# A change to a kernel

A Trainium2 kernel in raw Bass. Each change is traced through the code before it is run; then its result is given, and at the end why.

## The kernel

This version passes the check below. Parts that the changes do not touch are left out, as marked.

~~~python
import math
from contextlib import ExitStack
import concourse.bass as bass
from concourse import mybir
F32, F16, I32, U32 = mybir.dt.float32, mybir.dt.float16, mybir.dt.int32, mybir.dt.uint32
ALU = mybir.AluOpType
ACT = mybir.ActivationFunctionType
AX = mybir.AxisListType
P = 128
RSQRT_SEED = 0x5F3759DF
def product(shape):
    r = 1
    for n in shape:
        r *= n
    return r
def carve(region, at, shape, dt):
    size = 2 if dt == F16 else 4
    end = at + product(shape) * size
    v = region[:, at // 4:(end + 3) // 4]
    if dt != F32:
        v = v.bitcast(dt)
    if len(shape) > 1:
        names = [f"d{n}" for n in range(len(shape))]
        v = v.rearrange(f"p ({' '.join(names)}) -> p {' '.join(names)}", **dict(zip(names[1:], shape[1:])))
    return v, end
# ... lines 26 to 28 left out
        self.full32, at = carve(region, at, [2, D], F32)
        self.rows, at = carve(region, at, [2, 2 * D], F16)
        self.xT, at = carve(region, at, [2, 2 * D // P, P], F16)
        self.end = at
        self.var = sem(f"ln{n}_variance")
        self.full = sem(f"ln{n}_normed")
        self.rstd = sem(f"rstd{n % 2}")
        self.before = n // 2 * tiles
# ... lines 37 to 40 left out
class Moe:
    pass
def slots_of_tiles(rows, experts, tiles):
    return (rows + experts * (tiles * P - 1)) // (tiles * P)
def build(nc, x, ctx_t, wq, wk, wv, scale_q, scale_k, wo, bo, rw0, w_in0, b_in0, w_out0, b_out0,
          cw1_t, cw2_t, cb, rw1_t, rb1, w1_t, b1, w2_t, b2, out):
    T, D = x.shape
    DC = D // P
    NT = T // P
    NB = 2
    L = ctx_t.shape[1] // NB
    DH = scale_q.shape[0]
    HE = wq.shape[1]
    NH = HE // DH
    NP = NH // 2
    PW = 2 * L
    NS = NH * L
    KC = math.ceil(NS / P)
    E = rw0.shape[1]
    H0, H1 = b_in0.shape[1] * P // E, b1.shape[1] * P // E
    TILES = (2, 1)
    NSLOTS = [slots_of_tiles(2 * T, E, a) for a in TILES]
    NQS = [a * n for a, n in zip(TILES, NSLOTS)]
    LAG = 2
    WS = 64.0
    PS = 1024.0
    LN_EPS, RMS_EPS = 1e-5, 1e-6
    CH = 1024
    NEG = -3.0e38
    VW_FIRST = 12
    VW_STEP = 4
    with ExitStack() as ctx:
        def sb(name, shape, dt):
            return ctx.enter_context(nc.sbuf_tensor(name, shape, dt))
        sems = {}
        def sem(name):
            if name not in sems:
                sems[name] = ctx.enter_context(nc.semaphore(name))
            return sems[name]
        W1R = sb("w1_region", [P, 16384], F32)
        W2R = sb("w2_region", [P, 16384], F32)
        WBR = sb("wb_region", [P, 8192], F32)
        X = sb("x_res", [P, NT, D], F32)
        SLR = sb("slot_region", [P, 4096], F32)
        STG = sb("staging", [P, 2, CH], F32)
        w1s, _ = carve(W1R, 0, [E * 2 * DC * H1], F16)
        w2s, _ = carve(W2R, 0, [E * 2 * (H1 // P) * D], F16)
        wb_in, at = carve(WBR, 0, [E * 2 * DC * H0], F16)
        wb_out, at = carve(WBR, at, [E * 2 * (H0 // P) * D], F16)
        PSUM = ctx.enter_context(nc.psum_tensor("banks", [P, 8, 512], F32))
        bank = [PSUM[:, i, :] for i in range(8)]
        def half(k, n):
            return bank[k][:, 256 * n:256 * n + 256].bitcast(F16).rearrange("p (a b) -> p a b", b=P)
        zt, at = carve(W1R, 0, [NP, NB, 2 * P + PW], F32)
        pb2, at = carve(W1R, at, [KC * P], F32)
        vwf, at = carve(W1R, at, [4, D], F32)
# ... lines 97 to 99 left out
        ctx_s, at = carve(W1R, ln1.end, [DC, NB * L], F32)
        cw2, at = carve(W1R, at, [DC, D], F32)
        cmb, at = carve(W1R, at, [DC, NB, P], F32)
        cmean, at = carve(W1R, at, [DC, NB], F32)
        cb_s, at = carve(W1R, at, [NB, D], F32)
        route0, _ = carve(W1R, ln1.end, [1600], F32)
        assert at <= 65536
        wk_s, at = carve(WBR, 0, [DC, HE], F32)
        wv_s, at = carve(WBR, at, [DC, HE], F32)
        wo_s, at = carve(WBR, at, [NP, D], F32)
        assert at <= 32768
        wq_h, at = carve(W2R, 0, [DC, HE], F16)
        wq_l, at = carve(W2R, at, [DC, HE], F16)
        kbh, at = carve(W2R, at, [NP, NB, 2, L], F16)
        kbl, at = carve(W2R, at, [NP, NB, 2, L], F16)
        vw, at = carve(W2R, at, [NB, KC, 2, D], F16)
        qsq, at = carve(W2R, at, [NP, P], F32)
        pb01, at = carve(W2R, at, [2, KC * P], F32)
        qh, at = carve(W2R, at, [NP, P], F16)
        ql, at = carve(W2R, at, [NP, P], F16)
        pth_at = at
        pth, at = carve(W2R, at, [KC, P], F16)
        ptl, at = carve(W2R, at, [KC, P], F16)
        bo_row, at = carve(W2R, at, [D], F32)
        ident_f, at = carve(W2R, at, [P], F32)
        heads2, at = carve(W2R, at, [P], F32)
# ... lines 126 to 131 left out
        before = sb("before", [P, P], F32)
# ... lines 133 to 148 left out
        mxs = heads[:, 0:NH]
# ... lines 150 to 158 left out
        rows_dram = [nc.dram_tensor("normed_rows", [T, 2 * D], F16).ap(),
                     nc.dram_tensor("gated_rows", [T, ROW1 // 2], U32).ap()]
        y_dram = nc.dram_tensor("sorted_y", [NQS[0] * P, D], F32).ap()
# ... lines 162 to 167 left out
        PRE = len(chunks)
        per = DC * H0
# ... lines 170 to 174 left out
        B_CH = len(chunks)
        per = DC * H1
# ... lines 177 to 184 left out
        NCH = len(chunks)
        A_CH = 16
        LATE = 2 * (per // CH)
        WITH_SLOTS = range(PRE + A_CH, NCH - LATE)
        def by_pool(k):
            return k < WITH_SLOTS.start and k % 2 == 0
        def scaled(k):
            return sum(by_pool(n) for n in range(k + 1))
        spare, _ = carve(W2R, (E - 2) * 2 * CH * 4, [2, CH], F32)
        RINGED = range(PRE + A_CH + 2, NCH - LATE - 2)
        def raw(k):
            return spare[:, k % 2, :] if k in RINGED and k % 4 >= 2 else STG[:, k % 2, :]
        def staged(k):
            hi = chunks[k][1]
            v = raw(k)[:, 0:product(hi.shape[1:])]
            if len(hi.shape) == 3:
                v = v.rearrange("p (a b) -> p a b", a=hi.shape[1])
            return v
        moes = []
        for layer, (H, wa, wb, b_s) in enumerate(((H0, wb_in, wb_out, b_in0_s), (H1, w1s, w2s, b1_s))):
# ... lines 205 to 208 left out
            m.RING, m.AHEAD, m.YB = ((3, 2, 3), (8, 4, 4))[layer]
            m.rows, at = carve(SLR, 0, [m.RING, m.A, (2 * D, ROW1)[layer]], F16)
            m.xT, at = carve(SLR, at, [2, 2 * DC, m.SW], F16)
            m.y, at = carve(SLR, at, [m.YB, m.A, D], F32)
# ... lines 213 to 217 left out
            else:
                m.hh, at = carve(WBR, 0, [2, m.HC, m.SW], F16)
                m.hl, at = carve(WBR, at, [2, m.HC, m.SW], F16)
                m.g, at = carve(WBR, at, [2, m.HC, m.SW], F32)
                assert at <= 24576
                m.b2, _ = carve(WBR, 24576, [E * D], F32)
            moes.append(m)
        w_slot = STG[:, :, :].rearrange("p a b -> p (a b)").bitcast(F16).rearrange("p (s n) -> p s n", n=H1)
        NG_BUF = 3
        yg, at = carve(WBR, 0, [NG_BUF, 2, D], F32)
        ln2 = LayerNorm(2, sem, WBR, at, half(0, 0), D, NT)
        ln3 = LayerNorm(3, sem, WBR, ln2.end, half(1, 0), D, NT)
        onehot1, at = carve(SLR, 0, [2 * NT, P], F16)
        route1, at = carve(SLR, at, [1700], F32)
        second, at = carve(SLR, at, [NQS[1]], F32)
        slot_gates, at = carve(SLR, at, [NQS[1]], F32)
        assert ln3.end <= 24576 and at <= 16384
        token_gates = gates[:, :, :].rearrange("p c t -> p (c t)").rearrange("p (t c) -> p t c", c=2)
        behind = route1[:, 1040:1040 + NQS[1]]
        routes = [route0, route1]
        onehots = [onehot0, onehot1]
        GP = 4
        groups = [(a, min(a + GP, KC)) for a in range(0, KC, GP)]
        NG = len(groups)
        score_banks = PSUM[:, 3:6, 0:6 * L].rearrange("p b (h k) -> p b h k", k=L)
        SSQ = bank[5][:, 320:320 + NH]
        LOG = [bank[5][:, 400:400 + E]] * 2
        LOG1 = [bank[4][:, 400:400 + E], bank[5][:, 400:400 + E]]
        q_ps = PSUM[:, 1:3, :].rearrange("p b (j t) -> p (b j) t", t=P)
        o_ps = bank[0][:, 0:D]
        c_ps = [bank[6][:, 0:D], bank[7][:, 0:D]]
        FULL = NP // 3
        LAST = slice(FULL * 6, NH)
        def slot_columns(m, j):
            return bank[7 * (j % 2)].bitcast(F16)[:, 0:2 * DC * m.SW].rearrange("p (c t) -> p c t", t=m.SW)
        def slot_banks(m, j):
            b = 5 if m.A == 2 else 5 + j % 2
            return PSUM[:, b:b + m.A, 0:D]
        def hidden(m, j):
            b = 1 + 2 * (j % 2)
            return PSUM[:, b:b + 2, :].rearrange("p b (c t) -> p (b c) t", t=m.SW)[:, 0:m.HC, :]
        def made(layer, n):
            return layer * NSLOTS[0] + n
        def up_done(layer, n):
            return (sem("half_up"), 2 * n) if layer else (sem("slot_h"), n)
        def gathered(layer, j):
            k = j % moes[layer].RING
            first = TILES[0] * len(range(k, NSLOTS[0], moes[0].RING)) if layer and k < moes[0].RING else 0
            return sem(f"rows_gathered{k}"), 16 * (first + TILES[layer] * (j // moes[layer].RING + 1))
        block = ctx.enter_context(nc.Block())
        @block.sync
        def _(sp):
            def load(dst, src, name):
                sp.dma_start(dst, src).then_inc(sem(name), 16)
            def stage(k):
                if k in RINGED:
                    if k < RINGED.start + 2:
                        sp.wait_ge(sem("attn_done"), NT)
                    else:
                        sp.wait_ge(sem(f"chunk_lo{k % 2}"), k // 2 - 1)
                elif k >= 2:
                    sp.wait_ge(sem(f"chunk_lo{k % 2}"), k // 2)
                    if k == RINGED.stop:
                        sp.wait_ge(sem(f"chunk_lo{1 - k % 2}"), k // 2)
                loaded = sem(f"chunk_loaded{k % 4}")
                src = chunks[k][0]
                if src is None:
                    n = DC * E
                    for layer, w in enumerate((rw0, rw1_t)):
                        sp.dma_start(STG[:, k % 2, layer * n:(layer + 1) * n].rearrange("p (c e) -> p c e", c=DC),
                                     w.rearrange("(c p) e -> p c e", p=P)).then_inc(
                            loaded if layer else sem("router_loaded"), 16)
                    return
                dst = raw(k)[:, 0:product(src.shape[1:])]
                if len(src.shape) == 3:
                    dst = dst.rearrange("p (a b) -> p a b", a=src.shape[1])
                sp.dma_start(dst, src).then_inc(loaded, 16)
            load(ctx_s, ctx_t.rearrange("(c p) n -> p c n", p=P), "ctx_loaded")
# ... lines 296 to 320 left out
            def keep_rows(o, i):
                sp.wait_ge(o.lo, i + 1)
                kept = rows_v[0][i] if o.n == 1 else rows_v[1][i, :, 0:D].bitcast(F16)
                sp.dma_start(kept, o.rows[:, i % 2, :]).then_inc(sem(f"rows_kept{o.n}_{i % 2}"), 16)
            stage(PRE)
            stage(PRE + 1)
# ... lines 327 to 330 left out
            def keep_y(j):
                sp.wait_ge(sem("y_ready"), j + 1)
                sp.dma_start(yv[j], moes[0].y[:, j % moes[0].YB]).then_inc(sem(f"y_kept0_{j % moes[0].YB}"), 16)
# ... lines 334 to 356 left out
        def _(pool):
            g = nc.gpsimd
            chain = [0]
            def link(ins):
                chain[0] += 1
                ins.then_inc(sem("pool_chain"), 1)
                pool.wait_ge(sem("pool_chain"), chain[0])
            link(g.memset(neghalf[:, :], -0.5))
            link(g.memset(heads2, 0.0))
            link(g.memset(heads2[0:DH, 0:DH], 1.0))
            g.memset(heads2[DH:P, DH:P], 1.0).then_inc(sem("heads_ready"), 1)
            pool.wait_ge(sem("heads_ready"), 1)
            g.memset(zt, 0.0).then_inc(sem("zt_zeroed"), 1)
# ... lines 370 to 389 left out
            g.iota(iota_r[:, :], pattern=[[1, P]], base=0, channel_multiplier=0,
                   allow_small_or_imprecise_dtypes=True).then_inc(sem("consts_ready"), 1)
            def split_lo(k):
                pool.wait_ge(sem("chunk_scaled"), scaled(k))
                g.tensor_tensor(chunks[k][2], staged(k), chunks[k][1], ALU.subtract).then_inc(sem(f"chunk_lo{k % 2}"), 1)
            def vw_lo(n):
                pool.wait_ge(sem("vw_hi"), n + 1)
                g.tensor_tensor(vw[:, n // KC, n % KC, 1, :], vwf[:, n % 4, :], vw[:, n // KC, n % KC, 0, :],
                                ALU.subtract).then_inc(sem("vw_ready"), 1)
            def rstd(o, i):
                pool.wait_ge(o.var, i + 1)
                if i >= 2:
                    pool.wait_ge(o.full, i - 1)
                r = rv[:, o.n, i % 2, :]
                link(g.tensor_tensor(r[:, 0:1], mv[:, o.n, i % 2, 1:2], neghalf[:, :], ALU.pow))
                g.tensor_scalar(r[:, 1:2], mv[:, o.n, i % 2, 0:1], r[:, 0:1], -1.0, ALU.mult, ALU.mult).then_inc(o.rstd, 1)
            def rstd_both(a, b):
                for o, i in ((ln2, a), (ln3, b)):
                    pool.wait_ge(o.var, i + 1)
                    if i >= 2:
                        pool.wait_ge(o.full, i - 1)
                at2, at3 = 4 * ln2.n + 2 * (a % 2), 4 * ln3.n + 2 * (b % 2)
                rf, mf = (w.rearrange("p n b k -> p (n b k)") for w in (rv[:, :, :, :], mv[:, :, :, :]))
# ... lines 413 to 418 left out
            def q_rms(i):
                pool.wait_ge(sem("q_ms"), i + 1)
                v = rq[:, i % 2, :]
                link(g.tensor_tensor(v, v, neghalf[:, 0:1].to_broadcast([P, NH]), ALU.pow))
            def p_rows(i):
                return pb[i % 3][:, 0:NS].rearrange("p (h k) -> p h k", k=L)
            def scale_scores(i):
                pool.wait_ge(sem("scores_shifted"), i + 1)
                g.tensor_tensor(p_rows(i), p_rows(i), rq[:, i % 2, :, None].to_broadcast([P, NH, L]),
                                ALU.mult).then_inc(sem("scores_scaled"), 1)
            def norm_weights(i):
                pool.wait_ge(sem("row_sums"), i + 1)
                g.tensor_tensor(p_rows(i), p_rows(i), rs[:, :, None].to_broadcast([P, NH, L]),
                                ALU.mult).then_inc(sem("weights_ready"), 1)
# ... lines 433 to 451 left out
            def number_tokens(layer):
                NQ = NQS[layer]
                at_q = routes[layer][:, 128:128 + NT * NQ].bitcast(F16).rearrange("p (n q) -> p n q", q=NQ)
                num = tokens[:, :, :].rearrange("p t c -> p (t c)")[:, :, None].to_broadcast([P, 2 * NT, NQ])
                pool.wait_ge(sem("tiles_hot"), layer + 1)
                g.tensor_tensor(at_q, at_q, num, ALU.mult).then_inc(sem("places"), 1)
            def gather_rows(layer, j):
                m = moes[layer]
                for a in range(m.A):
                    if j >= m.RING:
                        pool.wait_ge(sem("slot_cols" if layer else "slot_tr"), made(layer, j - m.RING + 1))
                    q = m.A * j + a
                    g.indirect_dma_start(
                        out=m.rows[:, j % m.RING, a, :].bitcast((F16, U32)[layer]), out_offset=None,
                        in_=rows_dram[layer],
                        in_offset=bass.IndirectOffsetOnAxis(ap=index[:, q:q + 1], axis=0)).then_inc(
                        gathered(layer, j)[0], 16)
            def slot_rows(layer):
# ... lines 470 to 488 left out
            def gather_y(layer, i, ring):
                n = ring.shape[1]
                for c in range(2):
                    if i >= n:
                        pool.wait_ge(sem(f"y_used{layer}"), 2 * (i - n) + c + 1)
                    g.indirect_dma_start(
                        out=ring[:, i % n, c, :], out_offset=None, in_=y_dram,
                        in_offset=bass.IndirectOffsetOnAxis(ap=slots[:, i, c:c + 1], axis=0)).then_inc(
                        sem(f"y_gathered{layer}_{i % n}"), 16)
            def scatter_y(j):
                m = moes[1]
                pool.wait_ge(sem("y_gated"), j + 1)
                if j == 0:
                    pool.wait_ge(sem("residual_out"), 2 * 16)
                else:
                    pool.wait_ge(sem("y_scattered"), 16 * j)
                g.indirect_dma_start(
                    out=out, out_offset=bass.IndirectOffsetOnAxis(ap=back[:, j:j + 1], axis=0),
                    in_=m.y[:, j % m.YB, 0, :], in_offset=None, compute_op=ALU.add).then_inc(sem("y_scattered"), 16)
            slot_rows(0)
            g.iota(behind, pattern=[[P, NQS[1]]], base=T + 1, channel_multiplier=1,
                   allow_small_or_imprecise_dtypes=True).then_inc(sem("behind_ready"), 1)
            for s in range(NT + 5):
                if s < NT:
# ... lines 513 to 522 left out
        def _(act):
            s_ = nc.scalar
            def split_hi(k):
                act.wait_ge(sem(f"chunk_loaded{k % 4}"), 16 * (k // 4 + 1))
                if chunks[k][0] is None:
                    act.wait_ge(sem("router_loaded"), 16)
                s_.activation(chunks[k][1], staged(k), ACT.Copy, scale=WS).then_inc(sem(f"chunk_hi{k % 2}"), 1)
                if by_pool(k):
                    act.wait_ge(sem(f"chunk_hi{k % 2}"), k // 2 + 1)
                    s_.activation(staged(k), staged(k), ACT.Copy, scale=WS).then_inc(sem("chunk_scaled"), 1)
# ... lines 533 to 544 left out
            def k_hi():
                act.wait_ge(sem("k_normed"), 1)
                act.wait_ge(sem("kb_zeroed"), 1)
                for h in range(2):
                    rows = slice(h * DH, (h + 1) * DH)
                    s_.activation(kbh[rows, :, :, h, :], kf[rows].rearrange("p j (b k) -> p j b k", b=NB),
                                  ACT.Copy).then_inc(sem("kb_hi"), 1)
            def vw_hi(n):
                act.wait_ge(sem("vw_done"), n + 1)
                if n >= 4:
                    act.wait_ge(sem("vw_ready"), n - 3)
                s_.activation(vwf[:, n % 4, :], bank[6 + n % 2][:, 0:D], ACT.Copy, scale=WS)
                s_.activation(vw[:, n // KC, n % KC, 0, :], bank[6 + n % 2][:, 0:D], ACT.Copy, scale=WS).then_inc(
                    sem("vw_hi"), 1)
            def norm(o, i):
                act.wait_ge(o.rstd, o.before + i + 1)
                if i >= 2:
                    act.wait_ge(o.lo, i - 1)
                r = rv[:, o.n, i % 2, :]
                s_.activation(o.full32[:, i % 2, :], X[:, i, :], ACT.Identity, bias=r[:, 1:2], scale=r[:, 0:1]).then_inc(
                    o.full, 1)
            def norm_hi(o, i):
                act.wait_ge(o.full, i + 1)
                if i >= 2:
                    act.wait_ge(o.tr, i - 1)
                    if o.n in (1, 3):
                        act.wait_ge(sem(f"rows_kept{o.n}_{i % 2}"), 16 * (i // 2))
                s_.activation(o.rows[:, i % 2, 0:D], o.full32[:, i % 2, :], ACT.Copy).then_inc(o.hi, 1)
            def columns(o, i, user, earlier=0):
                act.wait_ge(o.tr, i + 1)
                if i >= 2:
                    act.wait_ge(sem(user), earlier + i - 1)
                s_.activation(o.xT[:, i % 2], o.ps, ACT.Copy).then_inc(o.cols, 1)
            def q_hi(i):
                act.wait_ge(sem("q_done"), i + 1)
                if i >= 1:
                    act.wait_ge(sem("scores_done"), i)
                s_.activation(qh, q_ps, ACT.Copy).then_inc(sem("q_hi"), 1)
                if i >= 1:
                    act.wait_ge(sem("ssq_done"), i)
                s_.activation(qsq, q_ps, ACT.Square, scale=1.0 / WS).then_inc(sem("q_sq"), 1)
            def exp(i):
                act.wait_ge(sem("scores_scaled"), i + 1)
                v = pb[i % 3][:, 0:NS]
                s_.activation(v, v, ACT.Exp, scale=1.0 / (WS * WS)).then_inc(sem("exp_done"), 1)
            def pt_hi(i, n):
                a, b = groups[n]
                act.wait_ge(sem("weights_tr"), NG * i + n + 1)
                if i >= 1:
                    act.wait_ge(sem("attn_done"), i)
                s_.activation(pth[:, a:b, :], bank[6 + (NG * i + n) % 2][:, 0:(b - a) * P].rearrange(
                    "p (c t) -> p c t", t=P), ACT.Copy).then_inc(sem("pt_hi"), 1)
# ... lines 597 to 629 left out
            def route(layer):
                act.wait_ge(sem("route_shift"), layer + 1)
                r = routes[layer]
                s_.activation(r[:, 0:NT * E], r[:, 0:NT * E], ACT.Exp).then_inc(sem("route_exp"), 1)
                s_.activation(r[:, 1152:1152 + NT], r[:, 1152:1152 + NT], ACT.Exp).then_inc(sem("route_exp"), 1)
            def slot_cols(j):
                m = moes[0]
                act.wait_ge(sem("slot_tr"), j + 1)
                if j >= 2:
                    act.wait_ge(*up_done(0, j - 1))
                s_.activation(m.xT[:, j % 2], slot_columns(m, j), ACT.Copy).then_inc(sem("slot_cols"), 1)
            def gelu(layer, j):
                m = moes[layer]
                v = m.g[:, j % 2]
                act.wait_ge(sem("h_biased"), made(layer, j + 1))
                s_.activation(v, v, ACT.Gelu_apprx_tanh).then_inc(sem("gelu"), 1)
                act.wait_ge(sem("gelu"), made(layer, j + 1))
                if j >= 2:
                    act.wait_ge(sem("slot_y"), made(layer, j - 1))
                s_.activation(m.hh[:, j % 2], v, ACT.Copy).then_inc(sem("h_hi"), 1)
# ... lines 650 to 677 left out
            def gate(j):
                m = moes[1]
                act.wait_ge(sem("y_ready"), made(1, j + 1))
                v = m.y[:, j % m.YB, 0, :]
                s_.activation(v, v, ACT.Copy, scale=slot_gates[:, j:j + 1]).then_inc(sem("y_gated"), 1)
# ... lines 683 to 689 left out
        def _(dve):
            v = nc.vector
            chain = [0]
            def link(ins):
                chain[0] += 1
                ins.then_inc(sem("dve_chain"), 1)
                dve.wait_ge(sem("dve_chain"), chain[0])
            dve.wait_ge(sem("scales_loaded"), 4 * 16)
# ... lines 698 to 703 left out
            for j in range(NP):
                dve.wait_ge(sem("k_sq"), j + 1)
                v.tensor_copy(kf[:, j, :], bank[3 + j % 2][:, 0:NB * L]).then_inc(sem("k_copied"), 1)
                dve.wait_ge(sem("k_ssq"), j + 1)
                v.tensor_scalar(ksq[:, j, :], bank[5][:, 0:NB * L], 1.0 / DH, RMS_EPS, ALU.mult, ALU.add).then_inc(
                    sem("k_ms"), 1)
            def stats(o, i):
                link(v.bn_stats(st6[:, o.n, :], X[:, i, :]))
                if i >= 2:
                    dve.wait_ge(o.full, i - 1)
                link(v.bn_aggr(mv[:, o.n, i % 2, :], st6[:, o.n, :]))
                v.tensor_scalar_add(mv[:, o.n, i % 2, 1:2], mv[:, o.n, i % 2, 1:2], LN_EPS).then_inc(o.var, 1)
# ... lines 716 to 719 left out
            y, t = k_tmp[:, 0, :], k_tmp[:, 1, :]
            dve.wait_ge(sem("k_ms"), NP)
            for part in range(2):
                kp = kv[:, part * half_n:(part + 1) * half_n]
                link(v.tensor_scalar(y.bitcast(I32), kp.bitcast(I32), -0.5, float(RSQRT_SEED), ALU.mult, ALU.add))
                for n in range(3):
# ... lines 726 to 731 left out
            for b in range(NB):
                dve.wait_ge(sem("mean_done"), b + 1)
                dve.wait_ge(sem("cb_loaded"), 32)
                v.tensor_tensor(cb_s[:, b, :], bank[3 + b][:, 0:D], cb_s[:, b, :], ALU.add).then_inc(
                    sem("ctx_bias_ready"), 1)
                dve.wait_ge(sem("ctx_bias_ready"), b + 1)
                link(v.tensor_scalar(ctx_bias[:, b, 0, :], cb_s[:, b, :], WS, None, ALU.mult))
                link(v.scalar_tensor_tensor(out=ctx_bias[:, b, 1, :], in0=cb_s[:, b, :], scalar=WS,
                                            in1=ctx_bias[:, b, 0, :], op0=ALU.mult, op1=ALU.subtract))
            def k_lo():
                for h in range(2):
                    dve.wait_ge(sem("kb_hi"), h + 1)
                    rows = slice(h * DH, (h + 1) * DH)
                    v.tensor_tensor(kbl[rows, :, :, h, :], kf[rows].rearrange("p j (b k) -> p j b k", b=NB),
                                    kbh[rows, :, :, h, :], ALU.subtract).then_inc(sem("kb_ready"), 1)
            def split_lo(k):
                dve.wait_ge(sem(f"chunk_hi{k % 2}"), k // 2 + 1)
                if k >= WITH_SLOTS.start and k % 2 == 0:
                    dve.wait_ge(sem("chunk_lo0"), k // 2)
                v.scalar_tensor_tensor(out=chunks[k][2], in0=staged(k), scalar=WS, in1=chunks[k][1],
                                       op0=ALU.mult, op1=ALU.subtract).then_inc(sem(f"chunk_lo{k % 2}"), 1)
            def norm_lo(o, i):
                dve.wait_ge(o.hi, i + 1)
                r = o.rows[:, i % 2, :]
                v.tensor_tensor(r[:, D:2 * D], o.full32[:, i % 2, :], r[:, 0:D], ALU.subtract).then_inc(o.lo, 1)
            def q_ms(i):
                dve.wait_ge(sem("ssq_done"), i + 1)
                if i >= 6:
                    dve.wait_ge(sem("logits_done"), i - 5)
                if i >= 2:
                    dve.wait_ge(sem("scores_scaled"), i - 1)
                v.tensor_scalar(rq[:, i % 2, :], SSQ, 1.0 / DH, RMS_EPS, ALU.mult, ALU.add).then_inc(sem("q_ms"), 1)
            def shift(i):
                dve.wait_ge(sem("scores_done"), i + 1)
                full = score_banks[:, 0:FULL, :, :]
                last = score_banks[:, FULL, 0:NH - FULL * 6, :]
                v.tensor_reduce(mxs[:, 0:FULL * 6].rearrange("p (b h) -> p b h", b=FULL), full, axis=AX.X, op=ALU.max)
                link(v.tensor_reduce(mxs[:, LAST], last, axis=AX.X, op=ALU.max))
                if i == 0:
                    dve.wait_ge(sem("kb_ready"), 2)
                if i >= 3:
                    dve.wait_ge(sem("weights_tr"), NG * (i - 2))
                row = pb[i % 3][:, 0:NS].rearrange("p (h k) -> p h k", k=L)
                v.tensor_tensor(row[:, 0:FULL * 6, :].rearrange("p (b h) k -> p b h k", b=FULL), full,
                                mxs[:, 0:FULL * 6].rearrange("p (b h) -> p b h", b=FULL)[:, :, :, None].to_broadcast(
                                    [P, FULL, 6, L]), ALU.subtract)
                v.tensor_tensor(row[:, LAST, :], last, mxs[:, LAST][:, :, None].to_broadcast([P, NH - FULL * 6, L]),
                                ALU.subtract).then_inc(sem("scores_shifted"), 1)
            def sums(i):
                dve.wait_ge(sem("exp_done"), i + 1)
                if i >= 1:
                    dve.wait_ge(sem("weights_ready"), i)
                link(v.tensor_reduce(rs[:, :], pb[i % 3][:, 0:NS].rearrange("p (h k) -> p h k", k=L), axis=AX.X,
                                     op=ALU.add))
                link(v.reciprocal(rs[:, :], rs[:, :]))
                v.tensor_scalar(rs[:, :], rs[:, :], PS, None, ALU.mult).then_inc(sem("row_sums"), 1)
            def pt_lo(i, n):
                a, b = groups[n]
                dve.wait_ge(sem("pt_hi"), NG * i + n + 1)
                v.tensor_tensor(ptl[:, a:b, :], bank[6 + (NG * i + n) % 2][:, 0:(b - a) * P].rearrange(
                    "p (c t) -> p c t", t=P), pth[:, a:b, :], ALU.subtract).then_inc(sem("pt_lo"), 1)
            def q_lo(i):
                dve.wait_ge(sem("q_sq"), i + 1)
                v.tensor_tensor(ql, q_ps, qh, ALU.subtract).then_inc(sem("q_lo"), 1)
            def add_attn(i):
                dve.wait_ge(sem("attn_done"), i + 1)
                dve.wait_ge(ln0.full, i + 1)
                v.scalar_tensor_tensor(out=X[:, i, :], in0=o_ps, scalar=1.0 / (WS * PS), in1=X[:, i, :],
                                       op0=ALU.mult, op1=ALU.add).then_inc(sem("attn_added"), 1)
                dve.wait_ge(sem("attn_added"), i + 1)
            def logits(layer, i):
                dve.wait_ge(sem("logits_done"), NT * layer + i + 1)
                if layer == 0:
                    v.tensor_scalar(lg[:, i, :], LOG[i % 2], 1.0 / WS, None, ALU.mult).then_inc(sem("logits_read"), 1)
                else:
                    if i == 0:
                        dve.wait_ge(sem("rb_loaded"), 16)
                    v.scalar_tensor_tensor(out=lg[:, i, :], in0=LOG1[i % 2], scalar=1.0 / WS, in1=rbb[:, :],
                                           op0=ALU.mult, op1=ALU.add).then_inc(sem("logits_read"), 1)
            for s in range(NT + 9):
                if 0 <= s - 2 < NT:
# ... lines 813 to 846 left out
            def route(layer):
                r = routes[layer]
                SW, NQ, NSLOT = moes[layer].SW, NQS[layer], NSLOTS[layer]
                def cut(n):
                    return r[:, n * P:n * P + NT * E]
                def te(a):
                    return a.rearrange("p (t e) -> p t e", e=E)
                def et(a):
                    return a.rearrange("p (e t) -> p e t", e=E)
# ... lines 856 to 875 left out
                link(v.tensor_tensor(te(ex), lg[:, :, :], m1[:, :, None].to_broadcast([P, NT, E]), ALU.subtract))
                v.tensor_tensor(m2, m2, m1, ALU.subtract).then_inc(sem("route_shift"), 1)
                dve.wait_ge(sem("counts_done"), layer + 1)
                link(v.tensor_copy(et(tot), bank[7][:, 128:128 + NT * E].rearrange("p (t e) -> p e t", e=E)))
# ... lines 880 to 910 left out
                def gate_tokens(layer):
                    dve.wait_ge(sem("route_exp"), 2 * layer + 2)
                    link(v.tensor_reduce(best, te(ex), axis=AX.X, op=ALU.add))
                    if layer == 0:
                        link(v.reciprocal(gates[:, 0, :], best))
                        v.tensor_tensor(gates[:, 1, :], gates[:, 0, :], m2, ALU.mult).then_inc(sem("gates_ready"), 1)
                    else:
                        link(v.reciprocal(token_gates[:, :, 0], best))
                        v.scalar_tensor_tensor(out=token_gates[:, :, 1], in0=m2, scalar=-1.0, in1=token_gates[:, :, 0],
                                               op0=ALU.add, op1=ALU.mult).then_inc(sem("gates_ready"), 1)
                    dve.wait_ge(sem("gates_ready"), layer + 1)
                at_q = r[:, 128:128 + NT * NQ].bitcast(F16).rearrange("p (n q) -> p n q", q=NQ)
                v.tensor_tensor(at_q, iota_r[:, None, 0:NQ].to_broadcast([P, 2 * NT, NQ]),
                                qq[:, :, None].to_broadcast([P, 2 * NT, NQ]), ALU.is_equal).then_inc(sem("tiles_hot"), 1)
                if layer == 1:
                    gate_tokens(layer)
                for half in range(2):
                    n = slice(half * NT, (half + 1) * NT)
                    v.tensor_tensor(onehots[layer][:, n, :], iota_r[:, None, :].to_broadcast([P, NT, P]),
                                    rr[:, n, None].to_broadcast([P, NT, P]), ALU.is_equal).then_inc(sem("rows_hot"), 1)
                ge_e = r[:, 1376:1376 + NSLOT * (E - 1)].rearrange("p (s e) -> p s e", e=E - 1)
                link(v.tensor_tensor(ge_e, iota_r[:, 0:NSLOT, None].to_broadcast([P, NSLOT, E - 1]),
# ... lines 933 to 940 left out
                link(v.scalar_tensor_tensor(out=which, in0=sign, scalar=1.0, in1=bank[6][:, 0:NQ], op0=ALU.add,
                                            op1=ALU.mult))
                v.tensor_scalar(index[:, 0:NQ], which, -1.0, 0.0, ALU.add, ALU.max).then_inc(sem("routed"), 1)
                if layer == 1:
                    dve.wait_ge(sem("behind_ready"), 1)
# ... lines 946 to 951 left out
            def slot_cols(j):
                m = moes[1]
                dve.wait_ge(sem("slot_tr"), made(1, j + 1))
                if j >= 2:
                    dve.wait_ge(*up_done(1, j - 1))
                pair = m.rows[:, j % m.RING, 0, 2 * D:ROW1].bitcast(F32)
                v.scalar_tensor_tensor(out=slot_gates[:, j:j + 1], in0=pair[:, 1:2], scalar=second[:, j:j + 1],
                                       in1=pair[:, 0:1], op0=ALU.mult, op1=ALU.add)
                v.tensor_copy(m.xT[:, j % 2], slot_columns(m, j)).then_inc(sem("slot_cols"), 1)
            def expert_at(j):
                expert_of[j] = dve.value_load(expert[0:1, 0, j:j + 1], min_val=0, max_val=E - 1)
            def slot_weights(j, a):
                m = moes[1]
                if j >= 1:
                    dve.wait_ge(sem("half_up"), 2 * (j - 1) + a + 1)
                half = slice(a * m.H // 2, (a + 1) * m.H // 2)
                src = m.wa[:, bass.ds(expert_of[j] * (2 * DC * m.H), 2 * DC * m.H)].rearrange("p (s n) -> p s n", n=m.H)
                v.tensor_copy(w_slot[:, :, half], src[:, :, half]).then_inc(sem("slot_weights"), 1)
            def slot_bias(layer, j):
                m = moes[layer]
                dve.wait_ge(*up_done(layer, j + 1))
                if j >= 2:
                    dve.wait_ge(sem("h_lo"), made(layer, j - 1))
                bias = m.b[:, bass.ds(expert_of[j] * m.HC, m.HC)]
                v.scalar_tensor_tensor(out=m.g[:, j % 2], in0=hidden(m, j), scalar=1.0 / WS,
                                       in1=bias[:, :, None].to_broadcast([P, m.HC, m.SW]),
                                       op0=ALU.mult, op1=ALU.add).then_inc(sem("h_biased"), 1)
            def slot_lo(layer, j):
                m = moes[layer]
                dve.wait_ge(sem("h_hi"), made(layer, j + 1))
                v.tensor_tensor(m.hl[:, j % 2], m.g[:, j % 2], m.hh[:, j % 2], ALU.subtract).then_inc(sem("h_lo"), 1)
            def slot_out(layer, j):
                m = moes[layer]
                dve.wait_ge(sem("slot_y"), made(layer, j + 1))
                if j >= m.YB:
                    if layer == 0:
                        dve.wait_ge(sem(f"y_kept0_{j % m.YB}"), 16 * (j // m.YB))
                    else:
                        dve.wait_ge(sem("y_scattered"), 16 * (j - m.YB + 1))
                b2 = m.b2[:, bass.ds(expert_of[j] * D, D)]
                v.scalar_tensor_tensor(out=m.y[:, j % m.YB], in0=slot_banks(m, j), scalar=1.0 / WS,
                                       in1=b2[:, None, :].to_broadcast([P, m.A, D]),
                                       op0=ALU.mult, op1=ALU.add).then_inc(sem("y_ready"), 1)
# ... lines 995 to 1027 left out
            def add_linear(i):
                dve.wait_ge(ln2.full, i + 1)
                dve.wait_ge(sem("linear_done"), i + 1)
                v.scalar_tensor_tensor(out=X[:, i, :], in0=c_ps[i % 2], scalar=1.0 / WS, in1=X[:, i, :],
                                       op0=ALU.mult, op1=ALU.add).then_inc(sem("linear_added"), 1)
            route(0)
            slots_of_first()
            for k in range(NCH - LATE, NCH - LATE + 2):
                split_lo(k)
            def mark(ins):
                chain[0] += 1
                ins.then_inc(sem("dve_chain"), 1)
                return chain[0]
            for s in range(NT + 9):
# ... lines 1042 to 1058 left out
                if 0 <= b < NT:
                    if b >= 2:
                        dve.wait_ge(ln3.full, b - 1)
                    dve.wait_ge(sem("dve_chain"), stat_b)
                    stat_b = mark(v.bn_aggr(mv[:, ln3.n, b % 2, :], st6[:, ln3.n, :]))
                if 0 <= a < NT:
                    if a >= 2:
                        dve.wait_ge(ln2.full, a - 1)
                    dve.wait_ge(sem("dve_chain"), stat_a)
                    stat_a = mark(v.bn_aggr(mv[:, ln2.n, a % 2, :], st6[:, ln2.n, :]))
# ... lines 1069 to 1087 left out
        def _(pe):
            t = nc.tensor
            def mm(o, a, b, start, stop):
                return t.matmul(o, a, b, start=start, stop=stop)
            def three(o, ah, al, bh, bl, first, last):
                mm(o, ah, bh, first, False)
                mm(o, ah, bl, False, False)
                return mm(o, al, bh, False, last)
# ... lines 1096 to 1098 left out
            for s in range(NP + 1):
# ... lines 1100 to 1106 left out
                if s >= 1:
                    pe.wait_ge(sem("k_sq"), s)
                    if s >= 2:
                        pe.wait_ge(sem("k_ms"), s - 1)
                    mm(bank[5][:, 0:NB * L], heads2, ksq[:, s - 1, :], True, True).then_inc(sem("k_ssq"), 1)
            pe.wait_ge(sem("wv_loaded"), 16)
            for j in range(NP):
# ... lines 1114 to 1120 left out
            pe.wait_ge(sem("cw2_loaded"), 16)
            pe.wait_ge(sem("k_copied"), NP)
            for b in range(NB):
                for dc in range(DC):
                    last = mm(bank[3 + b][:, 0:D], cmb[:, dc, b, :], cw2[:, dc, :], dc == 0, dc == DC - 1)
                last.then_inc(sem("mean_done"), 1)
            pe.wait_ge(sem("wo_loaded"), 16)
            pe.wait_ge(sem("vt_copied"), NH)
            pe.wait_ge(sem("consts_ready"), 1)
            def v_wo(n):
                b, c = divmod(n, KC)
                if n >= 2:
                    pe.wait_ge(sem("vw_hi"), n - 1)
                js = [j for j in range(NP) if -P < P * c - PW * j < PW]
                for j in js:
                    o = P + P * c - PW * j
                    last = mm(bank[6 + n % 2][:, 0:D], zt[:, j, b, o:o + P], wo_s[:, j, :],
                              j == js[0], j == js[-1] and c < KC - 1)
                if c == KC - 1:
                    pe.wait_ge(sem("bo_loaded"), 16)
                    last = mm(bank[6 + n % 2][:, 0:D], ident_f, bo_row, False, True)
                last.then_inc(sem("vw_done"), 1)
            def transposed(o, i):
                pe.wait_ge(o.lo, i + 1)
                if i >= 1:
                    pe.wait_ge(o.cols, i)
                for c in range(2 * DC):
                    last = t.transpose(o.ps[:, c, :], o.rows[:, i % 2, c * P:(c + 1) * P], ident_h[:, :])
                last.then_inc(o.tr, 1)
            def q_proj(i):
                pe.wait_ge(ln0.cols, i + 1)
                if i == 0:
                    pe.wait_ge(sem("chunk_lo0"), 1)
                    pe.wait_ge(sem("chunk_lo1"), 1)
                if i >= 1:
                    pe.wait_ge(sem("q_lo"), i)
                xT = ln0.xT[:, i % 2]
                for j in range(NP):
                    w = slice(j * P, (j + 1) * P)
                    for dc in range(DC):
                        last = three(q_ps[:, j, :], wq_h[:, dc, w], wq_l[:, dc, w], xT[:, dc, :], xT[:, DC + dc, :],
                                     dc == 0, dc == DC - 1)
                last.then_inc(sem("q_done"), 1)
            def scores(i):
                pe.wait_ge(sem("q_lo"), i + 1)
                if i == 0:
                    pe.wait_ge(sem("kb_ready"), 2)
                    pe.wait_ge(sem("ctx_bias_ready"), NB)
                if i >= 1:
                    pe.wait_ge(sem("scores_shifted"), i)
                if i >= 7:
                    pe.wait_ge(sem("logits_read"), i - 6)
                b = i // (NT // NB)
                for j in range(NP):
                    kh = kbh[:, j, b].rearrange("p a k -> p (a k)")
                    kl = kbl[:, j, b].rearrange("p a k -> p (a k)")
                    last = three(bank[3 + j // 3][:, PW * (j % 3):PW * (j % 3 + 1)], qh[:, j, :], ql[:, j, :], kh, kl,
                                 True, True)
                    if j == NP - 1:
                        last.then_inc(sem("scores_done"), 1)
                    last = mm(SSQ[:, 2 * j:2 * j + 2], qsq[:, j, :], heads2[:, 0:DH + 1:DH], True, True)
                last.then_inc(sem("ssq_done"), 1)
            def weights_t(i, n):
                if n == 0:
                    pe.wait_ge(sem("weights_ready"), i + 1)
                if i == 0 and n == 0:
                    pe.wait_ge(sem("vw_ready"), NB * KC)
                if NG * i + n >= 2:
                    pe.wait_ge(sem("pt_lo"), NG * i + n - 1)
                a, b = groups[n]
                for c in range(a, b):
                    last = t.transpose(bank[6 + (NG * i + n) % 2][:, (c - a) * P:(c - a + 1) * P],
                                       pb[i % 3][:, c * P:(c + 1) * P], ident_f)
                last.then_inc(sem("weights_tr"), 1)
            def attn(i):
                pe.wait_ge(sem("pt_lo"), NG * (i + 1))
                pe.wait_ge(ln0.cols, min(NT, i + 5))
                if i >= 2:
                    pe.wait_ge(ln1.cols, i - 1)
                if i >= 1:
                    pe.wait_ge(sem("attn_added"), i)
                b = i // (NT // NB)
                for c in range(KC):
                    last = three(o_ps, pth[:, c, :], ptl[:, c, :], vw[:, b, c, 0, :], vw[:, b, c, 1, :],
                                 c == 0, c == KC - 1)
                last.then_inc(sem("attn_done"), 1)
            def logits(layer, o, i):
                pe.wait_ge(o.cols, i + 1)
                if i == 0:
                    pe.wait_ge(sem("chunk_lo0"), PRE // 2)
                    pe.wait_ge(sem("chunk_lo1"), PRE // 2)
                if i >= 1 + layer:
                    pe.wait_ge(sem("logits_read"), NT * layer + i - layer)
                if layer == 0:
                    pe.wait_ge(sem("scores_shifted"), min(NT, i + 6))
                for dc in range(DC):
                    last = three((LOG1 if layer else LOG)[i % 2], o.xT[:, i % 2, dc, :], o.xT[:, i % 2, DC + dc, :], rws[:, 0, layer, dc, :],
                                 rws[:, 1, layer, dc, :], dc == 0, dc == DC - 1)
                last.then_inc(sem("logits_done"), 1)
# ... lines 1220 to 1248 left out
            def route(layer):
# ... lines 1250 to 1254 left out
                mm(bank[7][:, 128:128 + NT * E], ones[:, :], hot, True, True)
                mm(bank[7][:, 256:256 + NT * E], before[:, :], hot, True, True).then_inc(sem("counts_done"), 1)
                NQ = NQS[layer]
                at_q = r[:, 128:128 + NT * NQ].bitcast(F16).rearrange("p (n q) -> p n q", q=NQ)
# ... lines 1259 to 1265 left out
            def slot_tr(layer, j):
                m = moes[layer]
                pe.wait_ge(*gathered(layer, j))
                if j >= 2:
                    pe.wait_ge(sem("slot_cols"), made(layer, j - 1))
                cols = slot_columns(m, j)
                for a in range(m.A):
                    for c in range(2 * DC):
                        last = t.transpose(cols[:, c, a * P:(a + 1) * P], m.rows[:, j % m.RING, a, c * P:(c + 1) * P],
                                           ident_h[:, :])
                last.then_inc(sem("slot_tr"), 1)
# ... lines 1277 to 1337 left out
            def linear(i):
                pe.wait_ge(ln2.cols, i + 1)
                if i >= 2:
                    pe.wait_ge(sem("linear_added"), i - 1)
                xT = ln2.xT[:, i % 2]
                for dc in range(DC):
                    three(c_ps[i % 2], xT[:, dc, :], xT[:, DC + dc, :], wc[:, 0, dc, :], wc[:, 1, dc, :], dc == 0, False)
                for n in range(2):
                    last = mm(c_ps[i % 2], ident_h[:, :], ctx_bias[:, i // (NT // NB), n, :], False, n == 1)
                last.then_inc(sem("linear_done"), 1)
# ... lines 1348 to 1360 left out
def kernel(**inputs):
# ... lines 1362 to 1365 left out
    D = a["x"].shape[-1]
    P_ = 128
    E = a["L0_ffn_b_in"].shape[0]
    def per_part(b):
        return b.reshape(E, -1, P_).transpose(2, 0, 1).reshape(P_, -1)
    def by_partition(w, n=1):
        w = w.reshape(E // n, n, -1, P_, w.shape[-1]).transpose(0, 3, 1, 2, 4)
        return w.reshape(E // n, P_, -1)
# ... lines 1374 to 1400 left out
    args = [nc.dram_tensor(k, v.shape, mybir.dt.from_np(v.dtype), kind="ExternalInput").ap() for k, v in arrays.items()]
    T = arrays["x"].shape[0]
    rows = 1 + T + slots_of_tiles(2 * T, E, 1) * P
    out = nc.dram_tensor("out", (rows, D), F32, kind="ExternalOutput").ap()
# ... lines 1405 to 1408 left out
~~~

## The check

Each version is built for the chip and then run in the instruction-level simulator with its race detector on. The run must end, and the outputs must be finite and agree with the reference within bounds. A version can fail by a data race, a semaphore race, a deadlock, NaN or inf, wrong values, a read of memory that it has not written, or a refusal by the build. The simulator fills memory that was never written with NaN and refuses most reads of bytes that still belong to an earlier tile.

## Change 1, to the kernel above

~~~diff
--- before.py
+++ after.py
@@ -248,6 +248,7 @@
         c_ps = [bank[6][:, 0:D], bank[7][:, 0:D]]
         FULL = NP // 3
         LAST = slice(FULL * 6, NH)
+        HEAD_PAIRS = ((12, 1), (0, 13), (14, 7), (6, 15), (2, 9), (8, 3), (4, 11), (10, 5))
         def slot_columns(m, j):
             return bank[7 * (j % 2)].bitcast(F16)[:, 0:2 * DC * m.SW].rearrange("p (c t) -> p c t", t=m.SW)
         def slot_banks(m, j):
@@ -1171,13 +1172,14 @@
                 if i >= 7:
                     pe.wait_ge(sem("logits_read"), i - 6)
                 b = i // (NT // NB)
+                for low, high in HEAD_PAIRS:
+                    at = [(h, bank[3 + h // 6][:, h % 6 * L:(h % 6 + 1) * L], slice(h % 2 * DH, (h % 2 + 1) * DH))
+                          for h in (low, high)]
+                    for n, (q, k) in enumerate(((qh, kbh), (qh, kbl), (ql, kbh))):
+                        for h, o, rows in at:
+                            last = mm(o, q[rows, h // 2, :], k[rows, h // 2, b, h % 2, :], n == 0, n == 2)
+                last.then_inc(sem("scores_done"), 1)
                 for j in range(NP):
-                    kh = kbh[:, j, b].rearrange("p a k -> p (a k)")
-                    kl = kbl[:, j, b].rearrange("p a k -> p (a k)")
-                    last = three(bank[3 + j // 3][:, PW * (j % 3):PW * (j % 3 + 1)], qh[:, j, :], ql[:, j, :], kh, kl,
-                                 True, True)
-                    if j == NP - 1:
-                        last.then_inc(sem("scores_done"), 1)
                     last = mm(SSQ[:, 2 * j:2 * j + 2], qsq[:, j, :], heads2[:, 0:DH + 1:DH], True, True)
                 last.then_inc(sem("ssq_done"), 1)
             def weights_t(i, n):
~~~

### Trace

1. Diff in order.
 - Hunk 1 adds `HEAD_PAIRS`, eight (even, odd) head pairs. It touches no memory by itself.
 - Hunk 2 replaces the per-`j` score product of 128 contracted rows by per-head products of 64 rows. It reads `qh`, `ql`, `kbh`, `kbl` and writes PSUM banks 3 to 5.
 - Hunk 2 also puts `scores_done` after the last head and moves all eight `SSQ` products (bank 5) behind it. `ssq_done` stays on the last of them.

2. Does every head appear once, with the right rows?
 - Low entries are 12, 0, 14, 6, 2, 8, 4, 10, all the evens below 16. High entries are 1, 13, 7, 15, 9, 3, 11, 5, all the odds.
 - `slice(h % 2 * DH, (h % 2 + 1) * DH)` gives the first half of the partitions for low and the second half for high.
 - `NP = NH // 2`, and `DH + DH` fills P by `heads2[DH:P, DH:P]`, with the test `heads2[:, 0:DH + 1:DH]` taking two head columns, so DH = 64. The pairs themselves imply NH = 16; the input shapes are not printed. Coverage closes for that size.

3. Do the columns agree with the old ones?
 - Old: `bank[3 + j // 3][:, PW * (j % 3):...]` with PW = 2L and head 2j + a at offset a·L.
 - New: `bank[3 + h // 6][:, h % 6 * L:...]`. For h = 1: j = 0, a = 1, old bank 3 column L, new bank 3 column L.
 - For h = 9: j = 4, a = 1, old bank 4 column 2L + L = 3L, new 9 % 6 = 3, bank 4 column 3L.
 - For h = 15: j = 7, a = 1, bank 5 column 3L both ways. This is the layout `score_banks` reads.

4. Are the operands legal and the values the same?
 - `q[rows, h // 2, :]` is [64, 128] and `k[rows, h // 2, b, h % 2, :]` is [64, L], both fp16 and both starting at partition 0 or 64, so the row position matches on the two sides. Output is fp32 with at most 6L columns per bank, already true.
 - `k_hi` writes `kbh[rows, :, :, h, :]` for exactly these rows, and `k_lo` writes the same part of `kbl`. The dropped half multiplied zeroed bytes. The three terms hi·hi, hi·lo, lo·hi are kept. Values are the same.
 - The names `at`, `rows`, `q`, `k`, `o` are local to `scores`, and `b` still holds the batch.

5. Does an interleaved `start` destroy an open accumulation?
 - In pair (12, 1) the issue order is 12 n0, 1 n0, 12 n1, 1 n1, 12 n2, 1 n2. Head 12 is in bank 5, head 1 in bank 3.
 - The other pairs: (0, 13) banks 3, 5; (14, 7) banks 5, 4; (6, 15) banks 4, 5; (2, 9) banks 3, 4; (8, 3) banks 4, 3; (4, 11) banks 3, 4; (10, 5) banks 4, 3.
 - A start clears bits of a whole bank, and no pair opens two groups in one bank. Groups of earlier pairs are already ended in issue order. The accumulate bits close on the pair table.

6. Can different row tiles run at once in one bank?
 - Even heads sit in row tile 0, odd heads in row tile 64. The Trainium skill's PSUM page says that matmuls from different row tiles may not access one bank at the same time, that software must order them, and that on the chip this raises a collision or leaves silently wrong sums.
 - Within a pair the two tiles alternate between two banks, so neighbours differ.
 - At the boundary from pair 1 to pair 2 the sequence is: head 12 n2 (tile 0, bank 5), head 1 n2 (tile 64, bank 3), head 0 n0 (tile 0, bank 3). Heads 1 and 0 are neighbours in different row tiles and in the same bank.
 - Does anything order them? Between the two there is no `wait_ge`. Head 0 only has to follow head 12 in its own tile. The Trainium skill's TensorE page puts starts of matmuls in distinct row tiles about 4 ns apart, so head 0 streams while head 1 streams. Completion in program order does not separate their writes; overlap is the purpose of row tiling.

7. Remaining boundaries, by hand:
 - 13 (tile 64, bank 5) then 14 (tile 0, bank 5): same bank.
 - 7 (bank 4) then 6 (bank 4): same.
 - 15 (bank 5) then 2 (bank 3): different.
 - 9 (bank 4) then 8 (bank 4): same. 3 (bank 3) then 4 (bank 3): same. 11 (bank 4) then 10 (bank 4): same.
 - So six of seven boundaries put neighbouring row tiles in one bank, on every trip i. Each output has 128 PSUM partitions, so all quadrants coincide too; the columns are disjoint, which does not help because the bank is what collides.

8. Semaphores: does the moved `scores_done` release a reader or writer early?
 - It is on head 5's third matmul, the last score product; TensorE completes matmuls in program order, so all heads are written. `q_hi(i)` waits `scores_done >= i` before rewriting `qh`; later `SSQ` products read only `qsq` and `heads2`. `qsq` is rewritten after `ssq_done >= i`. Counts stay one each per trip.
 - `q_lo` waits `q_sq`, and `scores` waits `q_lo >= i + 1`, so `qsq` is ready. `ql` is rewritten by `q_lo` only after a later `q_sq`, which waits `ssq_done`.
 - `kb_ready >= 2` at i = 0 is kept. No wait was removed, and none of the moved lines adds a cycle.

9. Bank 5 between `SSQ` and `shift`: `shift` waits only `scores_done`, then reads `full` (banks 3, 4) and then `last` (bank 5), while eight `SSQ` products may still write bank 5.
 - Before the change one such product, for j = 7, was also behind `scores_done`; now eight are. Each is two columns wide.
 - The reduction over 12 heads of L columns runs first on VectorE at one element per cycle. It may outlast them, but no semaphore enforces that. The bytes differ (columns 320 on, against 4L or fewer), so this is a secondary bank hazard, not an overlap of values.

10. Transition from row-tiled products to full-array `SSQ`: head 10 and head 5 use banks 4 and 3, `SSQ` uses bank 5, last touched at head 15, four pairs before. That place is likely clear: the skill's PSUM page names row tiles of one tiling mode, and `SSQ` contracts all 128 rows where the heads contract 64. `logits` in bank 5 is held by its own printed waits on `scores_shifted`.

11. Weighing. Values, shapes, flags and counts all hold. The fault that the printed lines support is in step 6: heads 1 and 0, in row tiles 64 and 0, write bank 3 with nothing between them, first at i = 0 and again at five more boundaries. It precedes the step 9 hazard and recurs on each trip. What remains open is whether the detector models collisions between row tiles; if it looks only at overlapping bytes, the version would go through. The forecast is a PSUM bank conflict reported as a data race, with moderate confidence.

Verdict before the run: it fails with a data race (chance of passing: 42 in 100).

### Result

The version failed with a data race.

~~~text
PsumBankConflict: PSUM bank conflict (core 0): PE WRITE(banks) and the earlier PE WRITE(banks) both use PSUM bank 3, partitions 0-31, and nothing orders them: the earlier instruction is PE instruction #142 and engine PE is only synchronized with PE instructions through #132. PSUM collision: two Tensor Engine matmuls from different row tiles (stationary operands at SBUF partitions 64 and 0, tiling mode 64x128) write the same PSUM bank quadrant (partitions 0-127 and 0-127) without ordering. The PE array runs different row tiles of one tiling mode concurrently; on trn2 this is NRT error 1004 (PSUM_COLLISION) at 4 or more fp32 columns per matmul and silently wrong sums at 1-2 columns.
Prior Instruction I-7440 :  PE Matmult out=[dt.float32@banks_set+1613:[[4096, 128], [1, 77]]] in=[dt.float16@w2_region_set+2101325:[[32768, 64], [1, 77]], dt.float16@w2_region_set+2124608:[[32768, 64], [1, 128]]] start_tensor_calc=False stop_tensor_calc=True tile_size=(64, 128) tile_position=(64, 0) 
Current Instruction I-7441 :  PE Matmult out=[dt.float32@banks_set+1536:[[4096, 128], [1, 77]]] in=[dt.float16@w2_region_set+4096:[[32768, 64], [1, 77]], dt.float16@w2_region_set+26432:[[32768, 64], [1, 128]]] start_tensor_calc=True stop_tensor_calc=False tile_size=(64, 128) tile_position=(0, 0) 
~~~

## Trying a fix

Step 6 found it. PE instruction #142 is head 1's last product (row tile 64, bank 3, column offset 77); the refused write is head 0's first (row tile 0, column offset 0). The repair needs a wait or an explicit drain wherever a bank passes from one row tile to another of the same tiling mode, including between non-neighbouring pairs.

~~~diff
--- before.py
+++ after.py
@@ -249,5 +249,5 @@
         FULL = NP // 3
         LAST = slice(FULL * 6, NH)
-        HEAD_PAIRS = ((12, 1), (0, 13), (14, 7), (6, 15), (2, 9), (8, 3), (4, 11), (10, 5))
+        HEAD_PAIRS = ((0, 7), (2, 9), (4, 11), (6, 13), (8, 15), (10, 5), (12, 1), (14, 3))
         def slot_columns(m, j):
             return bank[7 * (j % 2)].bitcast(F16)[:, 0:2 * DC * m.SW].rearrange("p (c t) -> p c t", t=m.SW)
@@ -765,4 +765,5 @@
             def shift(i):
                 dve.wait_ge(sem("scores_done"), i + 1)
+                dve.wait_ge(sem("ssq_done"), i + 1)
                 full = score_banks[:, 0:FULL, :, :]
                 last = score_banks[:, FULL, 0:NH - FULL * 6, :]
@@ -1173,5 +1174,8 @@
                     pe.wait_ge(sem("logits_read"), i - 6)
                 b = i // (NT // NB)
-                for low, high in HEAD_PAIRS:
+                for p, (low, high) in enumerate(HEAD_PAIRS):
+                    if p in (3, 6):
+                        last.then_inc(sem("row_tiles_done"), 1)
+                        pe.wait_ge(sem("row_tiles_done"), 2 * i + p // 3)
                     at = [(h, bank[3 + h // 6][:, h % 6 * L:(h % 6 + 1) * L], slice(h % 2 * DH, (h % 2 + 1) * DH))
                           for h in (low, high)]
~~~

Between waits, low and high heads own separate banks: 3 against 4, then 4 against 5 and 3, then 5 against 3. The two waits count 2i + 1 and 2i + 2, and scores_shifted orders the trips. The added ssq_done wait closes step 9's bank 5 hazard without a cycle, since no wait separates the heads from SSQ. The main remaining risk is how the detector treats the change between row-tiled and full-array products in bank 5. Chance of passing: 86 in 100.

The patched version passed the check.

The run confirms that two completion waits per trip, with the reordered pairs, satisfy the detector; the patched version was not run on a chip. The patch cures the fault and gives up overlap between row tiles only at those two waits. The forecast says that the added `ssq_done` wait closes step 9's hazard, but no run tested that hunk alone, and it may only repeat order that `q_ms(i)` already gives.

## Why change 1 failed

The deciding rule comes from the Trainium skill's PSUM page and the message: different row tiles may not write one bank at the same time, and software must order them.

Before the change `three` contracted all 128 rows in one row tile, so these lines had no second tile.

A chip would be harmed: at 77 columns the skill page and the message give error 1004 (not run).

The trace in hindsight. Step 6 decided it. Step 7's six of seven boundaries recount correctly, but waits at those six boundaries alone would leave heads 6 and 9, which are not neighbours, writing bank 4 from row tiles 0 and 64 with no wait between.

Step 4's "zeroed bytes" rests on left-out lines; only the wait on `kb_zeroed` is printed. The failing run settles step 11's doubt: the checker does model row tiles, and DH = 64 and L = 77 are confirmed.

Step 9 claims more than the printed lines support. It says that no semaphore keeps `SSQ` in bank 5 apart from `shift`, yet `q_ms(i)` runs on the same engine as `shift(i)` and waits `ssq_done` at `i + 1`. If it is called first, `shift` comes after all eight products. The call order is in left-out lines. The patched version adds the wait to `shift` itself, so its pass does not tell whether the hazard was there.

To carry over. When a full-row matmul is split into row tiles, list the bank, the output quadrants and the operands' start partition of each product in issue order, across loop-trip boundaries too: wherever a quadrant of a bank passes from one row tile to another of the same tiling mode, neighbours or not, the later product must be ordered after the earlier one's completion, by a wait of its own or an explicit drain, or through another engine, as `scores_shifted` does between trips.
